# Reordering the vector engine's max, shift and sum steps in the column-energy stage

A Trainium2 kernel in raw Bass, reviewed for correctness before it was run.

## The reference

~~~python
import numpy as np
import jax
import jax.numpy as jnp
def _softmax(x, axis=-1):
    return jax.nn.softmax(x, axis=axis)
def _gelu(x):
    return jax.nn.gelu(x, approximate=True)
def _silu(x):
    return jax.nn.silu(x)
def _sigmoid(x):
    return jax.nn.sigmoid(x)
def _layernorm(x, axis=-1, eps=1e-5):
    m = jnp.mean(x, axis=axis, keepdims=True)
    v = jnp.var(x, axis=axis, keepdims=True)
    return (x - m) / jnp.sqrt(v + eps)
def _scatter_add(tgt, idx, src, axis=0):
    return tgt.at[idx].add(src)
def _segment_sum(src, seg, n):
    return jax.ops.segment_sum(src, seg, n)
kernel_name = 'mk_conv_seq_d1_conv_nhwc96_fe286c'
def setup_inputs(seed: int = 0):
    np.random.seed(seed)
    _w = jnp.asarray
    def _rec_inputs():
        import jax
        import jax.numpy as jnp
        _gk = jax.random.key(seed)
        x = -9.26e-05 + 0.9999 * jax.random.normal(jax.random.fold_in(_gk, 1), (8, 512, 96, 96), jnp.float32)
        return x
    x = _rec_inputs()
    def _L0_conv_setup():
        import jax, jax.numpy as jnp
        import numpy as np
        B, C, H, W = (8, 512, 96, 96)
        CQ = C // 8
        NEG = jnp.float32(1e+30)
        ks = jax.random.split(jax.random.key(seed), 8)
        s = 0.05
        return {'x': jax.random.normal(ks[0], (B, C, H, W), jnp.float32), 'Wq': jax.random.normal(ks[1], (CQ, C), jnp.float32) * s, 'bq': jnp.zeros((CQ,), jnp.float32), 'Wk': jax.random.normal(ks[2], (CQ, C), jnp.float32) * s, 'bk': jnp.zeros((CQ,), jnp.float32), 'Wv': jax.random.normal(ks[3], (C, C), jnp.float32) * s, 'bv': jnp.zeros((C,), jnp.float32), 'gamma': jnp.full((1,), 0.1, jnp.float32)}
    _L0_conv_all = _L0_conv_setup()
    _L0_conv_in = {k: v for k, v in _L0_conv_all.items() if k in ('Wq', 'bq', 'Wk', 'bk', 'Wv', 'bv', 'gamma', )}
    del _L0_conv_all
    return {
        "x": x,
        "L0_conv_Wq": _L0_conv_in["Wq"],
        "L0_conv_bq": _L0_conv_in["bq"],
        "L0_conv_Wk": _L0_conv_in["Wk"],
        "L0_conv_bk": _L0_conv_in["bk"],
        "L0_conv_Wv": _L0_conv_in["Wv"],
        "L0_conv_bv": _L0_conv_in["bv"],
        "L0_conv_gamma": _L0_conv_in["gamma"],
    }
def reference(x, L0_conv_Wq, L0_conv_bq, L0_conv_Wk, L0_conv_bk, L0_conv_Wv, L0_conv_bv, L0_conv_gamma):
    import jax
    import jax.numpy as jnp
    def _L0_conv_ref(x, Wq, bq, Wk, bk, Wv, bv, gamma):
        import jax, jax.numpy as jnp
        import numpy as np
        B, C, H, W = (8, 512, 96, 96)
        CQ = C // 8
        NEG = jnp.float32(1e+30)
        q = jnp.einsum('oc,bchw->bohw', Wq, x) + bq[None, :, None, None]
        k = jnp.einsum('oc,bchw->bohw', Wk, x) + bk[None, :, None, None]
        v = jnp.einsum('oc,bchw->bohw', Wv, x) + bv[None, :, None, None]
        energy_H = jnp.einsum('bchw,bcgw->bhwg', q, k)
        eye = jnp.eye(H, dtype=x.dtype)
        energy_H = energy_H - NEG * eye[None, :, None, :]
        energy_W = jnp.einsum('bchw,bchv->bhwv', q, k)
        att = jax.nn.softmax(jnp.concatenate([energy_H, energy_W], axis=-1), axis=-1)
        att_H, att_W = (att[..., :H], att[..., H:])
        out_H = jnp.einsum('bcgw,bhwg->bchw', v, att_H)
        out_W = jnp.einsum('bchv,bhwv->bchw', v, att_W)
        return gamma * (out_H + out_W) + x
    def _gn(v, G=32, eps=1e-5):
        B_, H_, W_, C_ = v.shape
        g = v.reshape(B_, H_, W_, G, C_ // G)
        m = jnp.mean(g, axis=(1, 2, 4), keepdims=True)
        s = jnp.var(g, axis=(1, 2, 4), keepdims=True)
        return ((g - m) / jnp.sqrt(s + eps)).reshape(v.shape)
    def _ln_c(v, eps=1e-6):
        m = jnp.mean(v, axis=-1, keepdims=True)
        s = jnp.var(v, axis=-1, keepdims=True)
        return (v - m) / jnp.sqrt(s + eps)
    def _ln_t(v, eps=1e-5):
        m = jnp.mean(v, axis=-1, keepdims=True)
        s = jnp.var(v, axis=-1, keepdims=True)
        return (v - m) / jnp.sqrt(s + eps)
    def _to_tokens(v):
        B_, H_, W_, C_ = v.shape
        return v.reshape(B_, H_ * W_, C_)
    def _from_tokens(t, like):
        return t.reshape(like.shape)
    x = _L0_conv_ref(x, L0_conv_Wq, L0_conv_bq, L0_conv_Wk, L0_conv_bk, L0_conv_Wv, L0_conv_bv, L0_conv_gamma)
    return x
_drawn_inputs = setup_inputs
def setup_inputs(seed=0):
    import zlib
    import numpy as np
    out = dict(_drawn_inputs(seed))
    spreads = {'L0_conv_bq': (0.0, 0.321), 'L0_conv_bk': (0.0, 0.8), 'L0_conv_bv': (0.0, 0.8)}
    factors = {}
    for name, (base, spread) in spreads.items():
        noise = np.random.default_rng([zlib.crc32(name.encode()), seed]).standard_normal(out[name].shape)
        drawn = base * np.exp(spread * noise) if base else spread * noise
        out[name] = jnp.asarray(drawn.astype(out[name].dtype))
    for name, factor in factors.items():
        out[name] = (out[name] * factor).astype(out[name].dtype)
    return out
~~~

## The kernel before

This version failed with a data race:

~~~text
RaceCondition: Single-core race (core 0)
WRITE(E) without proper synchronization with prior op READ(E) which is DVE instruction #227, but this WRITE is only synchronized with DVE instructions through #225.
Prior Instruction I-3128 : DVE TensorReduce wait:S[c_masked]>=R[DVE_tmp_2889] out=[dt.float32@zs_set:[[192, 96], [1, 4]]] in=[dt.float32@E_set:[[1152, 96], [96, 4], [1, 96]]] op=AluOpType.add axis=AxisListType.X  update:S[z_summed]++1
Current Instruction I-3166 : DVE TensorTensor out=[dt.float32@E_set:[[1152, 96], [1, 384]]] in=[dt.float32@bank5_set:[[512, 96], [1, 384]], dt.float32@mx_set:R[DVE_tmp_3173][[192, 96], [1, 4], [0, 96]]] op=AluOpType.subtract  update:S[c_shifted]++1
~~~

~~~python
from contextlib import ExitStack
import concourse.bass as bass
from concourse import mybir
ALU = mybir.AluOpType
ACT = mybir.ActivationFunctionType
AX_X = mybir.AxisListType.X
F32 = mybir.dt.float32
F32R = mybir.dt.float32r
P = 128
N = 96
POS = N * N
ROWS = 4
CP = ROWS * N
CHUNKS = N // ROWS
PAIRS = CHUNKS // 2
TILES = CP // P
SUB = 2
SP_ = SUB * N
SUBS = N // SUB
ERING = 4
GROUP = 4
GROUPS = N // GROUP
RING = 3
TRIPLES = CHUNKS // RING
WIDE = 128
def criss_cross_attention(nc, x, wqk_t, wv_t, bqk, bv, gamma, out):
    B, C = x.shape[0], x.shape[1]
    CT = C // P
    CQ = wqk_t.shape[1] // 2
    assert x.shape[2] == N and x.shape[3] == N and C % P == 0 and 2 * CQ == P and CP % P == 0
    v_dram = nc.dram_tensor("v_scratch", (B, POS, C), F32, kind="Internal").ap()
    kq_dram = nc.dram_tensor("kq_scratch", (B, 2, CQ, POS), F32, kind="Internal").ap()
    e_dram = nc.dram_tensor("e_scratch", (2, B, N, N, N), F32, kind="Internal").ap()
    x_v = x.rearrange("b (t p) h w -> b p t (h w)", p=P)
    out_v = out.rearrange("b (t p) h w -> b p t (h w)", p=P)
    v_by_column = v_dram.rearrange("b (g w) c -> b g w c", g=N)
    v_by_row = v_dram.rearrange("b (h u) c -> b u h c", h=N)
    ctx = ExitStack()
    with ctx:
        def sb(name, shape, dt=F32, at=None):
            return (at or ctx).enter_context(nc.sbuf_tensor(name, shape, dt))
        def sem(name):
            return ctx.enter_context(nc.semaphore(name))
        X = sb("X", [P, CT, POS])
        Wv_hi = sb("Wv_hi", [P, CT, C], F32R)
        Wv_lo = sb("Wv_lo", [P, CT, C], F32R)
        Wqk_hi = sb("Wqk_hi", [P, CT, P], F32R)
        Wqk_lo = sb("Wqk_lo", [P, CT, P], F32R)
        bqk_sb = sb("bqk_sb", [P, 1])
        gamma_sb = sb("gamma_sb", [P, 1])
        kq = sb("kq", [P, 2, SP_])
        E = sb("E", [N, RING * GROUP, N])
        E_rows = E[:, 0:ERING * SUB, :].rearrange("p (e r) n -> p e r n", r=SUB)
        E_cols = E[:, :, :].rearrange("p (e r) n -> p e r n", r=GROUP)
        mx = sb("mx", [N, 2, N])
        zs = sb("zs", [N, 2, N])
        with ExitStack() as s1:
            x_split = sb("x_split", [P, 2, 2, CT, CP], F32R, s1)
            gap = sb("gap", [P, POS - 4 * CT * CP - (TILES + 1) * C], F32, s1)
            v_out = sb("v_out", [P, TILES, C], F32, s1)
            bv_row = sb("bv_row", [P, C], F32, s1)
        with ExitStack() as s2:
            KQ = sb("KQ", [P, POS], F32, s2)
        with ExitStack() as s3:
            V = sb("V", [P, RING, ROWS, C], F32, s3)
            Pe = sb("Pe", [N, RING, ROWS, N], F32, s3)
            Pt = sb("Pt", [P, RING, CP + WIDE - N], F32, s3)
            st = sb("st", [N, 4, N], F32, s3)
            ident = sb("ident", [N, N], F32, s3)
        slot_rows = 2 * CT * CP // N
        gap_rows = (gap.shape[1]) // N
        bank = [ctx.enter_context(nc.psum_tensor(f"bank{i}", [P, 512], F32)) for i in range(8)]
        v_ps, kq_ps, e_ps = bank[0:2], bank[2:4], bank[4:6]
        ce_ps = bank[5:8]
        t_ps, o_ps = bank[2:5], bank[6:8] + bank[0:2]
        consts_in = sem("consts_in")
        kq_padded = sem("kq_padded")
        w_hi_made = sem("w_hi_made")
        w_lo_made = sem("w_lo_made")
        x_in = [sem(f"x_in{j}") for j in range(2)]
        bv_in = sem("bv_in")
        x_hi_made = sem("x_hi_made")
        x_lo_made = sem("x_lo_made")
        v_summed = sem("v_summed")
        v_evicted = sem("v_evicted")
        v_stored = [sem(f"v_stored{j}") for j in range(TILES)]
        kq_summed = sem("kq_summed")
        kq_evicted = sem("kq_evicted")
        kq_stored = sem("kq_stored")
        sync_stages = sem("sync_stages")
        kq_in = sem("kq_in")
        e_summed = sem("e_summed")
        e_maxed = sem("e_maxed")
        e_shifted = sem("e_shifted")
        e_exped = sem("e_exped")
        e_stored = [sem(f"e_stored{j}") for j in range(ERING)]
        q_gathered = sem("q_gathered")
        c_summed = sem("c_summed")
        c_maxed = sem("c_maxed")
        c_shifted = sem("c_shifted")
        c_exped = sem("c_exped")
        c_masking = sem("c_masking")
        c_masked = sem("c_masked")
        c_stored = [sem(f"c_stored{j}") for j in range(RING)]
        z_summed = sem("z_summed")
        ident_made = sem("ident_made")
        st_turned = sem("st_turned")
        st_step = sem("st_step")
        st_exped = sem("st_exped")
        f_turned = sem("f_turned")
        f_made = sem("f_made")
        v_in = [sem(f"v_in{j}") for j in range(RING)]
        p_in = [sem(f"p_in{j}") for j in range(RING)]
        pads_made = sem("pads_made")
        p_scaled = sem("p_scaled")
        p_turned = sem("p_turned")
        pt_made = sem("pt_made")
        o_summed = sem("o_summed")
        o_added = sem("o_added")
        out_stored = [sem(f"out_stored{j}") for j in range(2)]
        def g_no(b, along, p, c):
            return b * (2 * CHUNKS) + CHUNKS * along + p * RING + c
        START = {x_in[0]: 16, x_in[1]: 16, kq_stored: 16, **{s: 16 for s in v_stored + e_stored + c_stored},
                 out_stored[0]: 16 * PAIRS, out_stored[1]: 16 * PAIRS,
                 kq_evicted: 3, v_evicted: 2, v_summed: TILES + 1, e_shifted: 2, c_shifted: 3, e_summed: 1,
                 c_summed: 2, pt_made: 3, p_turned: 3, o_summed: 2 * ROWS + 1, o_added: 4}
        def past(s, n):
            return n + START[s]
        block = ctx.enter_context(nc.Block())
        @block.sync
        def _(sp):
            for s in (*x_in, *v_stored, kq_stored, *e_stored, *c_stored, *out_stored):
                sp.sem_inc(s, START[s])
            sp.dma_start(X[:, 0, 0:CT * C].rearrange("p (t n) -> p t n", t=CT),
                         wv_t.rearrange("(t p) n -> p t n", p=P)).then_inc(consts_in, 16)
            sp.dma_start(X[:, 1, 0:CT * P].rearrange("p (t n) -> p t n", t=CT),
                         wqk_t.rearrange("(t p) n -> p t n", p=P)).then_inc(consts_in, 16)
            sp.dma_start(bqk_sb[:, :], bqk).then_inc(consts_in, 16)
            sp.dma_start(gamma_sb[:, :], gamma.to_broadcast((P, 1))).then_inc(consts_in, 16)
            sp.wait_ge(w_hi_made, 2)
            sp.wait_ge(w_lo_made, 2)
            def load_x(b, p, c):
                j, n = c % 2, p + c // 2
                sp.wait_ge(x_in[j], past(x_in[j], 16 * (b * PAIRS + n)))
                sp.wait_ge(out_stored[j], past(out_stored[j], 16 * ((b - 1) * PAIRS + n + 1)))
                at = bass.ds((p * 2 + c) * CP, CP)
                sp.dma_start(X[:, :, at], x_v[b, :, :, at]).then_inc(x_in[j], 16)
            def store_v(b, p, c, s):
                sp.wait_ge(v_evicted, past(v_evicted, b * (TILES * CHUNKS) + p * (2 * TILES) + TILES * c + s + 1))
                sp.dma_start(v_dram[b, bass.ds(p * (2 * CP) + (TILES * c + s) * P, P), :], v_out[:, s, :])\
                    .then_inc(v_stored[s], 16)
            def store_kq(b, p, c, v):
                u = 2 * c + v
                sp.wait_ge(kq_evicted, past(kq_evicted, b * SUBS + p * 4 + u + 1))
                sp.dma_start(kq_dram[b, :, :, bass.ds((p * 4 + u) * SP_, SP_)].rearrange("t c n -> c t n"),
                             kq[0:CQ, :, :]).then_inc(kq_stored, 16)
            def store_e(b, p, c, v):
                u = 2 * c + v
                sp.wait_ge(e_exped, b * SUBS + p * 4 + u + 1)
                sp.dma_start(e_dram[1, b, :, bass.ds((p * 4 + u) * SUB, SUB), :], E_rows[:, u % ERING, :, :])\
                    .then_inc(e_stored[u % ERING], 16)
            def load_kq(b, first_row, rows):
                at = slice(first_row * N, (first_row + rows) * N)
                sp.dma_start(KQ[:, at], kq_dram[b, :, :, at].rearrange("t c n -> (t c) n")).then_inc(kq_in, 16)
            def store_c(b, p, c):
                sp.wait_ge(c_masked, b * GROUPS + p * RING + c + 1)
                sp.dma_start(e_dram[0, b, :, bass.ds((p * RING + c) * GROUP, GROUP), :], E_cols[:, c, :, :])\
                    .then_inc(c_stored[c], 16)
            def load_attention(b, along, p, c):
                g = g_no(b, along, p, c)
                at = bass.ds((p * RING + c) * ROWS, ROWS)
                sp.wait_ge(p_turned, past(p_turned, g - 2))
                sp.dma_start(Pe[:, c, :, :], e_dram[along, b, :, at, :]).then_inc(p_in[c], 16)
                sp.wait_ge(o_summed, past(o_summed, (g - 2) * ROWS))
                sp.dma_start(V[0:N, c, :, :], (v_by_row if along else v_by_column)[b, :, at, :])\
                    .then_inc(v_in[c], 16)
            def store_out(b, p, c):
                sp.wait_ge(o_added, past(o_added, (b * (2 * CHUNKS) + CHUNKS + p * 2 + c + 1) * ROWS))
                at = bass.ds((p * 2 + c) * CP, CP)
                sp.dma_start(out_v[b, :, :, at], X[:, :, at]).then_inc(out_stored[c % 2], 16)
            def next_x(b, p, c, drains):
                load_x(b, p, c)
                if drains:
                    store_out(b - 1, p, c + 2)
            def first_stage(b, drains):
                next_x(b, 0, 2, drains)
                sp.dma_start(bv_row[:, :], bv.to_broadcast((P, C))).then_inc(bv_in, 16)
                def stores(p, c, part_of_kq=False):
                    store_kq(b, p, c, 0)
                    store_v(b, p, c, 0)
                    if part_of_kq:
                        load_kq(b, 2 * slot_rows, gap_rows)
                    store_v(b, p, c, 1)
                    store_kq(b, p, c, 1)
                    store_e(b, p, c, 0)
                    store_v(b, p, c, 2)
                    store_e(b, p, c, 1)
                with sp.Fori(0, PAIRS - 3) as p:
                    for c in range(2):
                        next_x(b, p, c + 3, drains)
                        stores(p, c)
                for c in range(5):
                    if c < 3:
                        next_x(b, PAIRS - 3, c + 3, drains and c == 0)
                    stores(PAIRS - 3, c)
                sp.wait_ge(v_summed, past(v_summed, (b + 1) * (TILES * CHUNKS) - TILES))
                sp.wait_ge(kq_stored, past(kq_stored, 16 * (b * SUBS + (2 * slot_rows + gap_rows) // SUB + 1)))
                load_kq(b, 0, slot_rows)
                stores(PAIRS - 1, 1, part_of_kq=True)
            def other_stages(b, last):
                sp.wait_ge(v_summed, past(v_summed, (b + 1) * (TILES * CHUNKS)))
                load_kq(b, slot_rows, slot_rows)
                for s in range(TILES):
                    sp.wait_ge(v_stored[s], past(v_stored[s], (b + 1) * (16 * CHUNKS)))
                sp.sem_inc(sync_stages, 1)
                sp.wait_ge(kq_stored, past(kq_stored, (b + 1) * (16 * SUBS)))
                load_kq(b, 2 * slot_rows + gap_rows, N - 2 * slot_rows - gap_rows)
                with sp.Fori(0, TRIPLES) as p:
                    for c in range(RING):
                        store_c(b, p, c)
                for j in range(ERING):
                    sp.wait_ge(e_stored[j], past(e_stored[j], (b + 1) * (16 * SUBS // ERING)))
                sp.sem_inc(sync_stages, 1)
                for j in range(RING):
                    sp.wait_ge(c_stored[j], past(c_stored[j], (b + 1) * (16 * TRIPLES)))
                sp.sem_inc(sync_stages, 1)
                for c in range(RING):
                    load_attention(b, 0, 0, c)
                with sp.Fori(1, TRIPLES) as p:
                    for c in range(RING):
                        load_attention(b, 0, p, c)
                if last:
                    for c in range(RING):
                        load_attention(b, 1, 0, c)
                    with sp.Fori(0, CHUNKS // (2 * RING) - 1) as p:
                        for c in range(2 * RING):
                            load_attention(b, 1, p * 2 + 1 + c // RING, c % RING)
                            store_out(b, p * RING, c)
                    for c in range(RING):
                        load_attention(b, 1, TRIPLES - 1, c)
                        store_out(b, PAIRS - RING, c)
                    for c in range(RING):
                        store_out(b, PAIRS - RING, RING + c)
                else:
                    with sp.Fori(0, TRIPLES - 1) as p:
                        for c in range(RING):
                            load_attention(b, 1, p, c)
                    for c in range(RING):
                        load_attention(b, 1, TRIPLES - 1, c)
                        if c:
                            store_out(b, 0, c - 1)
                    for c in range(2):
                        next_x(b + 1, 0, c, True)
            for c in range(2):
                load_x(0, 0, c)
            first_stage(0, False)
            with sp.Fori(0, B - 1) as b:
                other_stages(b, False)
                first_stage(b + 1, True)
            other_stages(B - 1, True)
            for j in range(2):
                sp.wait_ge(out_stored[j], past(out_stored[j], 16 * PAIRS * B))
        @block.gpsimd
        def _(pool):
            def split_x(b, p, c):
                pool.wait_ge(x_hi_made, b * CHUNKS + p * 2 + c + 1)
                nc.gpsimd.tensor_tensor(x_split[:, c % 2, 1, :, :], X[:, :, bass.ds((p * 2 + c) * CP, CP)],
                                        x_split[:, c % 2, 0, :, :].bitcast(F32), ALU.subtract)\
                    .then_inc(x_lo_made, 1)
            def mask(b, p, c):
                pool.wait_ge(c_exped, b * GROUPS + p * RING + c + 1)
                pool.sem_inc(c_masking, 1)
                nc.gpsimd.affine_select(out=E_cols[:, c, :, :], in_=E_cols[:, c, :, :], compare_op=ALU.not_equal,
                                        fill=0.0, base=0, pattern=[[0, GROUP], [-1, N]], channel_multiplier=1)\
                    .then_inc(c_masked, 1)
            def scale(b, along, p, c):
                pool.wait_ge(p_in[c], 16 * (b * (2 * TRIPLES) + along * TRIPLES + p + 1))
                f = mx[:, along, bass.ds((p * RING + c) * ROWS, ROWS)].unsqueeze(2).to_broadcast((N, ROWS, N))
                nc.gpsimd.tensor_tensor(Pe[:, c, :, :], Pe[:, c, :, :], f, ALU.mult)\
                    .then_inc(p_scaled, 1)
            with pool.Fori(0, B) as b:
                with pool.Fori(0, PAIRS) as p:
                    for c in range(2):
                        split_x(b, p, c)
                with pool.Fori(0, TRIPLES) as p:
                    for c in range(RING):
                        mask(b, p, c)
                pool.wait_ge(c_summed, past(c_summed, (b + 1) * (2 * GROUPS)))
                pool.sem_inc(c_masking, 1)
                nc.gpsimd.memset(ident[:, :], 0.0).then_inc(ident_made, 1)
                pool.wait_ge(ident_made, b * 2 + 1)
                pool.sem_inc(c_masking, 1)
                nc.gpsimd.affine_select(out=ident[:, :], in_=ident[:, :], compare_op=ALU.not_equal, fill=1.0,
                                        base=0, pattern=[[-1, N]], channel_multiplier=1).then_inc(ident_made, 1)
                nc.gpsimd.memset(V[N:P, 0, :, :], 0.0).then_inc(pads_made, 1)
                pool.wait_ge(f_made, (b + 1) * 2)
                scale(b, 0, 0, 0)
                nc.gpsimd.memset(V[N:P, 1, :, :], 0.0).then_inc(pads_made, 1)
                scale(b, 0, 0, 1)
                nc.gpsimd.memset(V[N:P, 2, :, :], 0.0).then_inc(pads_made, 1)
                scale(b, 0, 0, 2)
                for along in range(2):
                    with pool.Fori(1 - along, TRIPLES) as p:
                        for c in range(RING):
                            scale(b, along, p, c)
        @block.scalar
        def _(act):
            act.sem_inc(kq_evicted, START[kq_evicted])
            act.sem_inc(pt_made, START[pt_made])
            act.wait_ge(consts_in, 64)
            nc.scalar.activation(Wv_hi[:, :, :], X[:, 0, 0:CT * C].rearrange("p (t n) -> p t n", t=CT),
                                 ACT.Copy).then_inc(w_hi_made, 1)
            nc.scalar.activation(Wqk_hi[:, :, :], X[:, 1, 0:CT * P].rearrange("p (t n) -> p t n", t=CT),
                                 ACT.Copy).then_inc(w_hi_made, 1)
            def round_x(b, p, c):
                j, n = c % 2, p + c // 2
                act.wait_ge(x_in[j], past(x_in[j], 16 * (b * PAIRS + n + 1)))
                act.wait_ge(v_summed, past(v_summed, (b * CHUNKS + p * 2 + c - 1) * TILES))
                nc.scalar.activation(x_split[:, j, 0, :, :], X[:, :, bass.ds((p * 2 + c) * CP, CP)], ACT.Copy)\
                    .then_inc(x_hi_made, 1)
            def evict_kq(b, p, c, v):
                u = 2 * c + v
                act.wait_ge(kq_summed, b * CHUNKS + p * 2 + c + 1)
                act.wait_ge(e_summed, past(e_summed, b * SUBS + p * 4 + u))
                act.wait_ge(kq_stored, past(kq_stored, 16 * (b * SUBS + p * 4 + u)))
                for i in range(2):
                    rows = slice(i * CQ, (i + 1) * CQ)
                    last = nc.scalar.activation(kq[0:CQ, i, :], kq_ps[c % 2][rows, v * SP_:(v + 1) * SP_],
                                                ACT.Identity, bias=bqk_sb[rows, :])
                last.then_inc(kq_evicted, 1)
            def exponentials(b, p, c):
                act.wait_ge(e_shifted, past(e_shifted, b * SUBS + p * 4 + c + 1))
                nc.scalar.activation(E_rows[:, c % ERING, :, :], E_rows[:, c % ERING, :, :], ACT.Exp)\
                    .then_inc(e_exped, 1)
            def gather_q(b, p, c, v):
                u = (p * RING + c) * 2 + v
                act.wait_ge(c_summed, past(c_summed, b * (2 * GROUPS) + u - 1))
                src = KQ[CQ:2 * CQ, :].rearrange("p (h w) -> p w h", w=N)[:, bass.ds(u * 2, 2), :]
                nc.scalar.activation(kq[0:CQ, v, :].rearrange("p (w h) -> p w h", w=2), src, ACT.Copy)\
                    .then_inc(q_gathered, 1)
            def exponentials_c(b, p, c):
                act.wait_ge(c_shifted, past(c_shifted, b * GROUPS + p * RING + c + 1))
                nc.scalar.activation(E_cols[:, c % RING, :, :], E_cols[:, c % RING, :, :], ACT.Exp)\
                    .then_inc(c_exped, 1)
            def copy_turned(b, along, p, c):
                g = g_no(b, along, p, c)
                act.wait_ge(p_turned, past(p_turned, g + 1))
                act.wait_ge(o_summed, past(o_summed, (g - 2) * ROWS))
                nc.scalar.activation(Pt[0:N, c, 0:CP], t_ps[c][0:N, 0:CP], ACT.Copy)\
                    .then_inc(pt_made, 1)
            with act.Fori(0, B) as b:
                act.wait_ge(o_summed, past(o_summed, b * (2 * CHUNKS * ROWS)))
                round_x(b, 0, 0)
                def step(p, c, more):
                    evict_kq(b, p, c, 0)
                    if more:
                        round_x(b, p, c + 1)
                    evict_kq(b, p, c, 1)
                    exponentials(b, p, 2 * c)
                    exponentials(b, p, 2 * c + 1)
                with act.Fori(0, PAIRS - 1) as p:
                    for c in range(2):
                        step(p, c, True)
                for c in range(2):
                    step(PAIRS - 1, c, c == 0)
                act.wait_ge(kq_in, 64 * (b + 1))
                for c in range(RING):
                    for v in range(2):
                        gather_q(b, 0, c, v)
                    if c == RING - 1:
                        exponentials_c(b, 0, 0)
                with act.Fori(0, TRIPLES - 1) as p:
                    for c in range(RING, 2 * RING):
                        for v in range(2):
                            gather_q(b, p, c, v)
                        exponentials_c(b, p, c - 2)
                exponentials_c(b, TRIPLES - 1, 1)
                exponentials_c(b, TRIPLES - 1, 2)
                act.wait_ge(st_step, b * 6 + 3)
                nc.scalar.activation(st[:, 1:3, :], st[:, 1:3, :], ACT.Exp).then_inc(st_exped, 1)
                for along in range(2):
                    with act.Fori(0, TRIPLES) as p:
                        for c in range(RING):
                            copy_turned(b, along, p, c)
        @block.vector
        def _(dve):
            dve.sem_inc(v_evicted, START[v_evicted])
            dve.sem_inc(e_shifted, START[e_shifted])
            dve.sem_inc(c_shifted, START[c_shifted])
            dve.sem_inc(o_added, START[o_added])
            nc.vector.memset(kq[CQ:P, :, :], 0.0).then_inc(kq_padded, 1)
            for hi, lo, slot, n in ((Wv_hi, Wv_lo, 0, CT * C), (Wqk_hi, Wqk_lo, 1, CT * P)):
                dve.wait_ge(w_hi_made, slot + 1)
                nc.vector.tensor_tensor(lo[:, :, :], X[:, slot, 0:n].rearrange("p (t n) -> p t n", t=CT),
                                        hi[:, :, :].bitcast(F32), ALU.subtract).then_inc(w_lo_made, 1)
            def evict_v(b, p, c, s):
                t = TILES * c + s
                dve.wait_ge(v_summed, past(v_summed, b * (TILES * CHUNKS) + p * (2 * TILES) + t + 1))
                dve.wait_ge(v_stored[s], past(v_stored[s], 16 * (b * CHUNKS + p * 2 + c)))
                nc.vector.tensor_tensor(v_out[:, s, :], v_ps[t % 2][:, :], bv_row[:, :], ALU.add)\
                    .then_inc(v_evicted, 1)
            def shift(b, p, c):
                e = b * SUBS + p * 4 + c
                ps = e_ps[c % 2][0:N, 0:SP_].rearrange("p (r n) -> p r n", r=SUB)
                m = mx[:, 1, bass.ds((p * 4 + c) * SUB, SUB)]
                dve.wait_ge(e_summed, past(e_summed, e + 1))
                nc.vector.tensor_reduce(m, ps, AX_X, ALU.max).then_inc(e_maxed, 1)
                dve.wait_ge(e_stored[c % ERING], past(e_stored[c % ERING], 16 * (b * (SUBS // ERING) + p + c // ERING)))
                dve.wait_ge(e_maxed, e + 1)
                nc.vector.tensor_tensor(E_rows[:, c % ERING, :, :], ps, m.unsqueeze(2).to_broadcast((N, SUB, N)),
                                        ALU.subtract).then_inc(e_shifted, 1)
            def sum_z(b, p, c):
                dve.wait_ge(e_exped, b * SUBS + p * 4 + c + 1)
                nc.vector.tensor_reduce(zs[:, 1, bass.ds((p * 4 + c) * SUB, SUB)], E_rows[:, c % ERING, :, :],
                                        AX_X, ALU.add).then_inc(z_summed, 1)
            def group_of(p, c):
                ps = ce_ps[c % RING][0:N, 0:GROUP * N].rearrange("p (r n) -> p r n", r=GROUP)
                return ps, mx[:, 0, bass.ds((p * RING + c) * GROUP, GROUP)]
            def max_c(b, p, c):
                ps, m = group_of(p, c)
                dve.wait_ge(c_summed, past(c_summed, 2 * (b * GROUPS + p * RING + c + 1)))
                nc.vector.tensor_reduce(m, ps, AX_X, ALU.max).then_inc(c_maxed, 1)
            def shift_c(b, p, c):
                ps, m = group_of(p, c)
                dve.wait_ge(c_stored[c % RING], past(c_stored[c % RING], 16 * (b * TRIPLES + p + c // RING)))
                dve.wait_ge(c_maxed, b * GROUPS + p * RING + c + 1)
                nc.vector.tensor_tensor(E_cols[:, c % RING, :, :], ps, m.unsqueeze(2).to_broadcast((N, GROUP, N)),
                                        ALU.subtract).then_inc(c_shifted, 1)
            def sum_c(b, p, c):
                dve.wait_ge(c_masked, b * GROUPS + p * RING + c + 1)
                nc.vector.tensor_reduce(zs[:, 0, bass.ds((p * RING + c) * GROUP, GROUP)], E_cols[:, c % RING, :, :],
                                        AX_X, ALU.add).then_inc(z_summed, 1)
            def add_attention(b, along, p, c):
                for r in range(ROWS):
                    n = g_no(b, along, p, c) * ROWS + r
                    dve.wait_ge(o_summed, past(o_summed, n + 1))
                    at = (p * RING + c) * ROWS + r
                    if along:
                        xs = X[:, :, bass.ds(at * N, N)]
                    else:
                        xs = X[:, :, :].rearrange("p t (h w) -> p t h w", w=N)[:, :, :, at]
                    nc.vector.tensor_tensor(xs, o_ps[r][:, :].rearrange("p (t n) -> p t n", t=CT)[:, :, 0:N], xs,
                                            ALU.add).then_inc(o_added, 1)
            with dve.Fori(0, B) as b:
                dve.wait_ge(bv_in, 16 * (b + 1))
                def step(p, c):
                    evict_v(b, p, c, 0)
                    evict_v(b, p, c, 1)
                    shift(b, p, 2 * c)
                    evict_v(b, p, c, 2)
                    sum_z(b, p, 2 * c)
                    shift(b, p, 2 * c + 1)
                    sum_z(b, p, 2 * c + 1)
                for c in range(2):
                    step(0, c)
                with dve.Fori(1, PAIRS) as p:
                    for c in range(2):
                        step(p, c)
                max_c(b, 0, 0)
                for j in range(ERING):
                    dve.wait_ge(e_stored[j], past(e_stored[j], 16 * (b + 1) * (SUBS // ERING)))
                max_c(b, 0, 1)
                shift_c(b, 0, 0)
                max_c(b, 0, 2)
                shift_c(b, 0, 1)
                max_c(b, 0, 3)
                shift_c(b, 0, 2)
                sum_c(b, 0, 0)
                with dve.Fori(0, TRIPLES - 2) as p:
                    for c in range(4, 4 + RING):
                        max_c(b, p, c)
                        shift_c(b, p, c - 1)
                        sum_c(b, p, c - 3)
                for c in (4, 5):
                    max_c(b, TRIPLES - 2, c)
                    shift_c(b, TRIPLES - 2, c - 1)
                    sum_c(b, TRIPLES - 2, c - 3)
                shift_c(b, TRIPLES - 1, 2)
                for c in range(RING):
                    sum_c(b, TRIPLES - 1, c)
                turned = t_ps[0][0:N, 0:2 * N].rearrange("p (k n) -> p k n", k=2)
                steps = b * 6
                dve.wait_ge(st_turned, b + 1)
                dve.wait_ge(z_summed, (b + 1) * (SUBS + GROUPS))
                nc.vector.tensor_tensor(st[:, 0, :], turned[:, 0, :], mx[:, 0, :], ALU.max).then_inc(st_step, 1)
                dve.wait_ge(st_step, steps + 1)
                nc.vector.tensor_tensor(st[:, 1, :], mx[:, 0, :], st[:, 0, :], ALU.subtract).then_inc(st_step, 1)
                nc.vector.tensor_tensor(st[:, 2, :], turned[:, 0, :], st[:, 0, :], ALU.subtract).then_inc(st_step, 1)
                dve.wait_ge(st_exped, b + 1)
                nc.vector.tensor_tensor(st[:, 0, :], st[:, 1, :], zs[:, 0, :], ALU.mult).then_inc(st_step, 1)
                nc.vector.tensor_tensor(st[:, 3, :], turned[:, 1, :], st[:, 2, :], ALU.mult).then_inc(st_step, 1)
                dve.wait_ge(st_step, steps + 5)
                nc.vector.tensor_tensor(st[:, 0, :], st[:, 0, :], st[:, 3, :], ALU.add).then_inc(st_step, 1)
                dve.wait_ge(st_step, steps + 6)
                nc.vector.reciprocal(st[:, 3, :], st[:, 0, :]).then_inc(f_turned, 1)
                dve.wait_ge(f_turned, b * 4 + 1)
                nc.vector.tensor_scalar(st[:, 0, :], st[:, 3, :], gamma_sb[0:N, 0:1], None, ALU.mult)\
                    .then_inc(f_turned, 1)
                dve.wait_ge(f_turned, b * 4 + 2)
                nc.vector.tensor_tensor(st[:, 3, :], st[:, 2, :], st[:, 0, :], ALU.mult).then_inc(f_turned, 1)
                nc.vector.tensor_tensor(mx[:, 0, :], st[:, 1, :], st[:, 0, :], ALU.mult).then_inc(f_made, 1)
                dve.wait_ge(f_turned, b * 4 + 4)
                nc.vector.tensor_copy(mx[:, 1, :], t_ps[1][0:N, 0:N]).then_inc(f_made, 1)
                nc.vector.memset(Pt[N:P, :, :], 0.0).then_inc(pads_made, 1)
                nc.vector.memset(Pt[0:N, :, CP:], 0.0).then_inc(pads_made, 1)
                for along in range(2):
                    if along:
                        dve.wait_ge(o_added, past(o_added, (b * (2 * CHUNKS) + CHUNKS) * ROWS))
                        for c in range(RING):
                            add_attention(b, 1, 0, c)
                    with dve.Fori(along, TRIPLES) as p:
                        for c in range(RING):
                            add_attention(b, along, p, c)
        @block.tensor
        def _(pe):
            for s in (v_summed, e_summed, c_summed, p_turned, o_summed):
                pe.sem_inc(s, START[s])
            pe.wait_ge(kq_padded, 1)
            pe.wait_ge(w_hi_made, 2)
            pe.wait_ge(w_lo_made, 2)
            def project_v(b, p, c, s):
                j, t = c % 2, TILES * c + s
                pe.wait_ge(v_evicted, past(v_evicted, b * (TILES * CHUNKS) + p * (2 * TILES) + t - 1))
                at = slice(s * P, (s + 1) * P)
                for ct in range(CT):
                    for n, (lo, w) in enumerate(((0, Wv_hi), (0, Wv_lo), (1, Wv_hi))):
                        last = nc.tensor.matmul(v_ps[t % 2][:, :], x_split[:, j, lo, ct, at], w[:, ct, :],
                                                start=(ct == 0 and n == 0), stop=(ct == CT - 1 and n == 2))
                last.then_inc(v_summed, 1)
            def project_kq(b, p, c):
                j = c % 2
                pe.wait_ge(x_hi_made, b * CHUNKS + p * 2 + c + 1)
                pe.wait_ge(x_lo_made, b * CHUNKS + p * 2 + c + 1)
                pe.wait_ge(kq_evicted, past(kq_evicted, b * SUBS + p * 4 + 2 * (c - 1)))
                for ct in range(CT):
                    for n, (w, lo) in enumerate(((Wqk_hi, 0), (Wqk_hi, 1), (Wqk_lo, 0))):
                        last = nc.tensor.matmul(kq_ps[j][:, 0:CP], w[:, ct, :], x_split[:, j, lo, ct, :],
                                                start=(ct == 0 and n == 0), stop=(ct == CT - 1 and n == 2))
                last.then_inc(kq_summed, 1)
            def row_energies(b, p, c):
                pe.wait_ge(kq_evicted, past(kq_evicted, b * SUBS + p * 4 + c + 1))
                pe.wait_ge(e_shifted, past(e_shifted, b * SUBS + p * 4 + c - 1))
                for r in range(SUB):
                    at = slice(r * N, (r + 1) * N)
                    last = nc.tensor.matmul(e_ps[c % 2][0:N, at], kq[:, 1, at], kq[:, 0, at], start=True, stop=True)
                last.then_inc(e_summed, 1)
            def column_energies(b, p, c):
                pe.wait_ge(c_shifted, past(c_shifted, b * GROUPS + p * RING + c - 2))
                for v in range(2):
                    pe.wait_ge(q_gathered, 2 * (b * GROUPS + p * RING + c) + v + 1)
                    for r in range(2):
                        at = (2 * v + r) * N
                        k = KQ[:, :].rearrange("p (h w) -> p h w", w=N)[:, :, (p * RING + c) * GROUP + 2 * v + r]
                        last = nc.tensor.matmul(ce_ps[c][0:N, at:at + N], kq[:, v, r * N:(r + 1) * N], k,
                                                start=True, stop=True)
                    last.then_inc(c_summed, 1)
            def turn(b, along, p, c):
                g = g_no(b, along, p, c)
                pe.wait_ge(p_scaled, g + 1)
                pe.wait_ge(pt_made, past(pt_made, g - 2))
                for r in range(ROWS):
                    last = nc.tensor.transpose(t_ps[c][0:N, r * N:(r + 1) * N], Pe[:, c, r, :], ident[:, :])
                last.then_inc(p_turned, 1)
            def attend(b, along, p, c):
                g = g_no(b, along, p, c)
                pe.wait_ge(pt_made, past(pt_made, g + 1))
                pe.wait_ge(v_in[c], 16 * (b * (2 * TRIPLES) + along * TRIPLES + p + 1))
                for r in range(ROWS):
                    pe.wait_ge(o_added, past(o_added, g * ROWS + r - 3))
                    for ct in range(CT):
                        last = nc.tensor.matmul(o_ps[r][:, ct * WIDE:(ct + 1) * WIDE],
                                                V[:, c, r, ct * P:(ct + 1) * P], Pt[:, c, r * N:r * N + WIDE],
                                                start=True, stop=True)
                    last.then_inc(o_summed, 1)
            with pe.Fori(0, B) as b:
                pe.wait_ge(o_added, past(o_added, b * (2 * CHUNKS * ROWS)))
                def step(p, c):
                    project_kq(b, p, c)
                    project_v(b, p, c, 0)
                    project_v(b, p, c, 1)
                    row_energies(b, p, 2 * c)
                    project_v(b, p, c, 2)
                    row_energies(b, p, 2 * c + 1)
                for c in range(2):
                    step(0, c)
                with pe.Fori(1, PAIRS) as p:
                    for c in range(2):
                        step(p, c)
                pe.wait_ge(e_shifted, past(e_shifted, (b + 1) * SUBS))
                for c in range(RING):
                    column_energies(b, 0, c)
                with pe.Fori(1, TRIPLES) as p:
                    for c in range(RING):
                        column_energies(b, p, c)
                pe.wait_ge(ident_made, (b + 1) * 2)
                pe.wait_ge(z_summed, (b + 1) * (SUBS + GROUPS))
                nc.tensor.transpose(t_ps[0][0:N, 0:N], mx[:, 1, :], ident[:, :])
                nc.tensor.transpose(t_ps[0][0:N, N:2 * N], zs[:, 1, :], ident[:, :]).then_inc(st_turned, 1)
                pe.wait_ge(f_turned, b * 4 + 3)
                nc.tensor.transpose(t_ps[1][0:N, 0:N], st[:, 3, :], ident[:, :]).then_inc(f_turned, 1)
                pe.wait_ge(pads_made, (b + 1) * 5)
                for along in range(2):
                    turn(b, along, 0, 0)
                    with pe.Fori(0, TRIPLES - 1) as p:
                        for c in range(RING):
                            turn(b, along, p + (c + 1) // RING, (c + 1) % RING)
                            attend(b, along, p, c)
                    for c in range(RING):
                        if c < RING - 1:
                            turn(b, along, TRIPLES - 1, c + 1)
                        attend(b, along, TRIPLES - 1, c)
def kernel(**inputs):
    import numpy as np
    import concourse.bacc as bacc
    from concourse.bass_utils import run_bass_kernel_spmd
    w = {k: np.asarray(v) for k, v in inputs.items()}
    arrays = {
        "x": w["x"],
        "wqk_t": np.ascontiguousarray(np.concatenate([w["L0_conv_Wk"], w["L0_conv_Wq"]], 0).T),
        "wv_t": np.ascontiguousarray(w["L0_conv_Wv"].T),
        "bqk": np.concatenate([w["L0_conv_bk"], w["L0_conv_bq"]])[:, None],
        "bv": w["L0_conv_bv"][None, :],
        "gamma": w["L0_conv_gamma"][None, :],
    }
    nc = bacc.Bacc("TRN2", target_bir_lowering=False, num_devices=1)
    args = [nc.dram_tensor(f"in_{k}", a.shape, F32, kind="ExternalInput").ap() for k, a in arrays.items()]
    out = nc.dram_tensor("out", w["x"].shape, F32, kind="ExternalOutput").ap()
    criss_cross_attention(nc, *args, out)
    r = run_bass_kernel_spmd(nc, [{f"in_{k}": a for k, a in arrays.items()}], core_ids=[0])
    return r.results[0]["out"]
~~~

## The change

The column stage keeps three groups in flight through `E_cols`. Each group is maxed, shifted, exponentiated on the scalar engine, masked on GpSimd, then summed and stored. The change moves each `sum_c` ahead of the `max_c` that the next shift into the same slot waits for, so the existing `c_maxed` wait also proves that the old contents have been summed. No semaphore or instruction is added.

~~~diff
--- before.py
+++ after.py
@@ -458,27 +458,26 @@
                         step(p, c)
                 max_c(b, 0, 0)
                 for j in range(ERING):
                     dve.wait_ge(e_stored[j], past(e_stored[j], 16 * (b + 1) * (SUBS // ERING)))
-                max_c(b, 0, 1)
-                shift_c(b, 0, 0)
-                max_c(b, 0, 2)
-                shift_c(b, 0, 1)
-                max_c(b, 0, 3)
-                shift_c(b, 0, 2)
-                sum_c(b, 0, 0)
+                for c in range(1, 4):
+                    if c == 3:
+                        sum_c(b, 0, 0)
+                    max_c(b, 0, c)
+                    shift_c(b, 0, c - 1)
                 with dve.Fori(0, TRIPLES - 2) as p:
                     for c in range(4, 4 + RING):
+                        sum_c(b, p, c - 3)
                         max_c(b, p, c)
                         shift_c(b, p, c - 1)
-                        sum_c(b, p, c - 3)
                 for c in (4, 5):
+                    sum_c(b, TRIPLES - 2, c - 3)
                     max_c(b, TRIPLES - 2, c)
                     shift_c(b, TRIPLES - 2, c - 1)
-                    sum_c(b, TRIPLES - 2, c - 3)
+                sum_c(b, TRIPLES - 1, 0)
                 shift_c(b, TRIPLES - 1, 2)
-                for c in range(RING):
-                    sum_c(b, TRIPLES - 1, c)
+                sum_c(b, TRIPLES - 1, 1)
+                sum_c(b, TRIPLES - 1, 2)
                 turned = t_ps[0][0:N, 0:2 * N].rearrange("p (k n) -> p k n", k=2)
                 steps = b * 6
                 dve.wait_ge(st_turned, b + 1)
                 dve.wait_ge(z_summed, (b + 1) * (SUBS + GROUPS))
~~~

## The check

The check is the build for the chip, then a run in the instruction-level simulator with its race detector on. The run must end, and the outputs must be finite and agree with the reference within bounds. The ways it can end:

A. it passes
B. a data race: two accesses to the same memory (SBUF, PSUM or DRAM) that nothing orders, a PSUM bank conflict among them
C. a semaphore race: a wait that different increments can meet, or an increment or clear that is not ordered with a wait and can change what the wait sees
D. deadlock or hang: instructions wait on each other for ever, whether the build finds the cycle, the simulator stops, or the run times out
E. NaN or inf turns up in an output or on the way
F. wrong values: finite, but they differ from the reference by more than the check allows
G. a read of memory that was never written or still holds another tile's data, or an access out of bounds
H. the build refuses the kernel: no space, an operand or instruction that the hardware rules do not allow, or a check of the builder such as low-precision accumulation
I. the chip stops the program with an error

## The review, before the run

**The reported race.** `shift_c(g)` overwrites slot g%3, last read on the same engine by `sum_c(g-3)`. Its only wait on the vector engine itself is `c_maxed >= g+1`, that is, `max_c(g)`. The old order was max(3), shift(2), sum(0), max(4), shift(3), so the wait reached only #225 while sum(0) was #227. The new order is sum(g-3), max(g), shift(g-1), sum(g-2), max(g+1), shift(g), so waiting for max(g) covers sum(g-3). As the message shows, queue order alone is not accepted for this overwrite after the read, so the pair needs this wait or an explicit drain.

**Trip counts (8 triples, 24 groups).**
- The prologue does max 0–3, shift 0–2 and sum 0.
- The loop of 6 trips does sum 1–18, max 4–21 and shift 3–20.
- The pair does sum 19–20, max 22–23 and shift 21–22. The tail does sum 21, shift 23, sum 22, sum 23.
- Each group appears once. shift(23) waits for max(23), which follows sum(20).
- `z_summed` still gains 48+24 per batch, and its last increment is still the final vector reduce.

**Deadlock.** sum(g-2) needs exp(g-2), which the scalar engine issues after gather(g). That gather needs energies(g-1), which need shift(g-4), already issued. sum(21) needs gather(23), then energies(22), then shift(19), also issued. No cycle.

**Other column users.** The store is covered by `c_stored`, with one DMA in flight per slot. The PSUM banks are covered by `c_shifted` (energies(g) after shift(g-3)). The q buffer is covered by `c_summed`. The first shift follows max(0), after every `sum_z`, and the `e_stored` waits.

**Statistics.** `st_step` reaches 6 per batch and `f_turned` 4, with the PE increment ordered between vector ones. `pads_made` reaches 5 and `f_made` 2. Each reuse of `st` has a wait. The two-part softmax merge and the later transpose of its factors are algebraically right.

**Attention.** Pe, V, Pt and the t_ps banks turn over in threes and o_ps in fours; the waits match those depths. X is reread in the second direction only after the full `o_added` wait.

**Aliased scratch across batches: least trusted.** s1, s2 and s3 share one base. Per-partition element offsets:
- s1: x_split 0–6144, gap 6144–7168, v_out 7168–8704, bv_row 8704–9216.
- s3: V 0–6144, Pe 6144–7296, Pt 7296–8544, st 8544–8928, ident 8928–9024.

So `bv_row` lies over `ident`. Every `turn` reads `ident`, up to group 47 of the batch.

In `first_stage(b + 1, True)` the sync engine issues `sp.dma_start(bv_row[:, :], bv.to_broadcast((P, C)))` right after `next_x(b, 0, 2, drains)`. Its strongest knowledge of the PE comes from `load_attention(b, 1, TRIPLES - 1, 2)`, where g = 47 within the batch:
- `past(p_turned, g - 2)` proves turns 0–44.
- `past(o_summed, (g - 2) * ROWS)` proves attends 0–44. PE order puts turn 45 before attend 44, so turn 45 is covered too.
- The later `store_out` waits on `o_added` reach only group 28. The `out_stored` waits concern chunks 0–2.

Turns 46 and 47, eight transposes reading `ident`, are therefore unordered with the `bv_row` write. In time the DMA probably lands after them, but the earlier message counted only what the wait value proves ("only synchronized … through #225"). The detector should object at the first batch change, provided it compares addresses rather than tensor names. The previous run stopped in batch 0's column stage and never reached this point.

Other aliased writers are covered. `round_x` waits for all `o_summed`, `evict_v` follows PE work that waits for all `o_added`, and the KQ loads come later still.

**Numerics and build.** Shapes, dtypes and operands are unchanged. The row stage and the start of the column stage have already built and run.

Chances: A 24%, B 65%, C 3%, D 3%, E 1%, F 2%, G 1%, H 1%, I 0%.
Forecast: B

## The result

The version failed with a data race.

~~~text
RaceCondition: Single-core race (core 0)
WRITE(bv_row) without proper synchronization with prior op READ(ident) which is PE instruction #2275, but this WRITE is only synchronized with PE instructions through #2251. The current op is SDMA packets on HWDGE queue of SP (qSPDynamicHW) engines 0,1,2,3,4,5,6,7,8,9,10,11,12,13,14,15 (#329 on engine 0).
Prior Instruction I-4758 :  PE Matmult out=[dt.float32@bank4_set+288:[[512, 96], [1, 96]]] in=[dt.float32@ident_set:[[96, 96], [1, 96]], dt.float32@Pe_set+1056:[[1152, 96], [1, 96]]] start_tensor_calc=True stop_tensor_calc=True is_transpose=True tile_size=(128, 128) tile_position=(0, 0)  update:S[p_turned]++1
Current Instruction I-899 :  SP DMACopy out=[dt.float32@bv_row_set:[[512, 128], [1, 512]]] in=[dt.float32@in_bv_set:[[0, 128], [1, 512]]] queue=qSPDynamicHW mode=Copy oob_is_err=True cce_op=AluOpType.bypass single_packet=False ant_dge_precooked=True  update:S[bv_in]+=16
~~~

## The repair

A later version passed the same check. Against the failing version:

~~~diff
--- before.py
+++ after.py
@@ -184,6 +184,7 @@
                     store_out(b - 1, p, c + 2)
             def first_stage(b, drains):
                 next_x(b, 0, 2, drains)
+                sp.wait_ge(o_summed, past(o_summed, b * (2 * CHUNKS * ROWS)))
                 sp.dma_start(bv_row[:, :], bv.to_broadcast((P, C))).then_inc(bv_in, 16)
                 def stores(p, c, part_of_kq=False):
                     store_kq(b, p, c, 0)
~~~

## Why

**Cause.** Two tensors of different stages share bytes, and the second one's fill waits for too little of the first one's use. The scopes `s1` and `s3` both close at once, so both begin at the same base. Counted in fp32 per partition, `bv_row` takes 8704–9216 and `ident` takes 8928–9024. On partitions 0–95 every write of `bv_row` therefore overwrites `ident`. The message names the pair as WRITE(bv_row) against READ(ident), so the detector compares addresses, not names.

**Which read.** The printed transpose writes `bank4_set+288` and reads `Pe_set+1056`. Bank 4 is `t_ps[2]`, and 1056 = 2·384 + 3·96, so it is the last transpose, r = 3, of a `turn` with c = 2.

The PE instruction number fixes the trip. Batch 0 issues:
- 24 chunks × (12 + 3·12 + 2·2) = 1248 in the row stage;
- 24 × 4 = 96 column energies;
- 3 transposes for the statistics;
- 48 × (4 + 16) = 960 in attention.

The total is 2307. After turn 47 only attends 46 and 47 remain, 32 matmuls, so turn 47 ends at 2307 − 32 = #2275. That is the number in the message.

**What the sync engine knew.** In PE order the end of the batch runs attend 44, turn 46, attend 45, turn 47, attend 46, attend 47. Counting back from #2275 inclusive come turn 47 (4 instructions), attend 45 (16) and turn 46 (4), so attend 44 ends at #2251, the other number in the message.

That bound comes from the last `load_attention`, where g = 47. It executes `sp.wait_ge(o_summed, past(o_summed, (g - 2) * ROWS))`, which proves attends 0–44. Nothing stronger about the PE follows before `sp.dma_start(bv_row[:, :], bv.to_broadcast((P, C)))`. The `store_out` in the preceding `next_x` waits on `o_added` for groups 0–28 only. The `out_stored` waits concern early chunks. The eight transposes of turns 46 and 47 are unordered with the DMA, and the tool reports the last of them.

**Relation to the change.** The reordered vector steps did not cause this. The allocation and the sync engine's code are the same in the version before, which stopped in batch 0's column stage, at a shift following DVE #227, and never reached a batch change. The run now passes all of batch 0's column stage without a report on `E`, so the reordering did its work and uncovered the next fault.

**The repair.** The single added line, `sp.wait_ge(o_summed, past(o_summed, b * (2 * CHUNKS * ROWS)))`, stands before the `bv_row` DMA. For b = 1 it asks for 192 increments beyond START, which is 48 groups × 4 rows. The last comes from attend 47, which follows turn 47 in PE order and also waits on `pt_made`, itself made only after `p_turned` counts turn 47. Every read of `ident` in the batch is then finished. This is real ordering, not a silenced check.

For b = 0 the value is START, met as soon as the PE has done its opening `sem_inc`. It adds no cycle: all attention loads of the old batch are issued before this point, and the vector engine does not wait on `bv_in` until the next batch.

**Not settled.** The message lists the transpose as the prior op and the DMA as the current one, so in this run the simulator took the read first. No run shows the opposite order, or what values it would have given.

## On a chip

It could do harm: if the DMA landed first, `bv` values would replace the identity under the transposes of turns 46 and 47, or of turn 47 alone, and the transposed row-attention weights for up to the last eight rows of any batch but the last would be wrong. Whether the DMA lands that early depends on timing on the chip, where nothing was run; the Trainium skill's "Trainium Architecture — The Big Picture" calls unsynchronised concurrent access to the same memory a real hazard. The rest is read from the code.

## The review in hindsight

The review was right in letter and cause. Two steps decided it: working out the offsets of `s1` and `s3`, which put `bv_row` over `ident`, and then asking what the sync engine had proved about the PE before that DMA. Its claim that `past(o_summed, (g - 2) * ROWS)` "proves attends 0–44" is the message's #2251, and "Turns 46 and 47, eight transposes reading `ident`" ends at #2275.

It also looked past the changed lines, noting that the earlier run "stopped in batch 0's column stage", so a clean repair of the first race said nothing about later stages. The remark that in time the DMA "probably lands after them" agrees with the message, which lists the transpose as the prior op; the forecast did not depend on it.

## What to carry to other kernels

When a kernel with a detected race is fixed, only the code up to the point where that run stopped has been exercised; the later stages and the wrap from one batch to the next still need reading. Where scopes overlay scratch memory, list the byte ranges, and for each first write of a new stage find the last readers and writers of every tensor beneath it. Then compute what the writer's strongest wait proves: a ring wait of the form g − 2 can leave the last trips of the old stage open, so check that the writer waits at the stage boundary for the full count of an event that completes after all those accesses, or for later work of an engine that has itself waited for that count.
